# A change to a kernel

A Trainium2 kernel in raw Bass. Each change is traced through the code before it is run; then its result is given, and at the end why.

## The inputs

From the reference program:

~~~python
kernel_name = 'mk_gnn_resnorm_d1_gnn_r16_9d0d69'
_drawn_inputs = setup_inputs
def setup_inputs(seed: int=0):
    np.random.seed(seed)
    _w = jnp.asarray
    def _rec_inputs():
        import jax
        import jax.numpy as jnp
        _gk = jax.random.key(seed)
        x = -0.0003713 + 1 * jax.random.normal(jax.random.fold_in(_gk, 1), (6250, 256), jnp.float32)
        src = jax.random.randint(jax.random.fold_in(_gk, 2), (100000,), 0, 6250, jnp.int32)
        dst = jax.random.randint(jax.random.fold_in(_gk, 3), (100000,), 0, 6250, jnp.int32)
        _o = jnp.argsort(dst, stable=True)
        src = src[_o]
        dst = dst[_o]
        return (x, src, dst)
    x, src, dst = _rec_inputs()
    def _L0_gnn_setup():
        import jax, jax.numpy as jnp
        import numpy as np
        N_NODES = 3125
        def _gcn_layer(h_in, W, b, src, dst, norm_edge, n_nodes):
            h = h_in @ W
            msg = h[src] * norm_edge[:, None]
            agg = jax.ops.segment_sum(msg, dst, num_segments=n_nodes)
            return agg + b
        key = jax.random.key(seed)
        ks = jax.random.split(key, 8)
        n, c_in, c_out = (N_NODES, 256, 256)
        hid = 2 * c_out
        E = 50000
        x = jax.random.normal(ks[0], (n, c_in), dtype=jnp.float32)
        edge_index = jax.random.randint(ks[1], (2, E), 0, n, dtype=jnp.int64)
        def glorot(k, fan_in, fan_out):
            s = jnp.sqrt(6.0 / (fan_in + fan_out)).astype(jnp.float32)
            return jax.random.uniform(k, (fan_in, fan_out), jnp.float32, -s, s)
        return {'x': x, 'edge_index': edge_index, 'W1': glorot(ks[2], c_in, hid), 'b1': jnp.zeros((hid,), jnp.float32), 'W2': glorot(ks[3], hid, hid), 'b2': jnp.zeros((hid,), jnp.float32), 'W3': glorot(ks[4], hid, c_out), 'b3': jnp.zeros((c_out,), jnp.float32)}
    _L0_gnn_all = _L0_gnn_setup()
    _L0_gnn_in = {k: v for k, v in _L0_gnn_all.items() if k in ('W1', 'b1', 'W2', 'b2', 'W3', 'b3')}
    del _L0_gnn_all
    return {'x': x, 'src': src, 'dst': dst, 'L0_gnn_W1': _L0_gnn_in['W1'], 'L0_gnn_b1': _L0_gnn_in['b1'], 'L0_gnn_W2': _L0_gnn_in['W2'], 'L0_gnn_b2': _L0_gnn_in['b2'], 'L0_gnn_W3': _L0_gnn_in['W3'], 'L0_gnn_b3': _L0_gnn_in['b3']}
def setup_inputs(seed=0):
    import zlib
    import numpy as np
    out = dict(_drawn_inputs(seed))
    spreads = {'L0_gnn_b1': (0.0, 0.267), 'L0_gnn_b2': (0.0, 0.1), 'L0_gnn_b3': (0.0, 0.1)}
    factors = {'L0_gnn_W1': 8.0}
    for name, (base, spread) in spreads.items():
        noise = np.random.default_rng([zlib.crc32(name.encode()), seed]).standard_normal(out[name].shape)
        drawn = base * np.exp(spread * noise) if base else spread * noise
        out[name] = jnp.asarray(drawn.astype(out[name].dtype))
    for name, factor in factors.items():
        out[name] = (out[name] * factor).astype(out[name].dtype)
    return out
~~~

## The kernel

This version passes the check below. Parts that the changes do not touch are left out, as marked.

~~~python
from contextlib import ExitStack
import concourse.bass as bass
from concourse import mybir
from concourse.alu_op_type import AluOpType as ALU
F32 = mybir.dt.float32
BF16 = mybir.dt.bfloat16
I32 = mybir.dt.int32
ACT = mybir.ActivationFunctionType
AX = mybir.AxisListType
P = 128
SLOTS = 18
FRONT = 9
# ... lines 13 to 19 stand in the diff
    N, C = x.shape
    E = src.shape[0]
    HID = W1.shape[1]
    T = -(-N // P)
    LAST = N - (T - 1) * P
    CH = -(-E // P)
    RA = -(-CH // P)
    COLS = RA * P
    WHOLE = E // P
    REST = E - WHOLE * P
    SWEEP = -(-CH // SLOTS)
    KC, KH = C // P, HID // P
    WIDTH = [C, HID, C]
# ... lines 33 to 38 stand in the diff
    with ctx:
        def sb(name, shape, dt=F32):
            return ctx.enter_context(nc.sbuf_tensor(name, shape, dt))
        def sem(name):
            return ctx.enter_context(nc.semaphore(name))
        table = [nc.dram_tensor(f"table{i}", (T * P, w), F32).ap() for i, w in enumerate(WIDTH)]
# ... lines 45 to 58 stand in the diff
        ident = sb("ident", [P, P])
# ... lines 60 to 75 stand in the diff
        bad = sb("bad", [1, 3])
        base_i = sb("base_i", [1, T + 1], I32)
        need_i = sb("need_i", [1, T], I32)
        slot0_i = sb("slot0_i", [1, T + 1], I32)
        general_i = sb("general_i", [1, 1], I32)
        w1 = sb("w1", [P, KC, HID])
        w2 = sb("w2", [P, KH, HID])
        w3 = sb("w3", [P, KH, C])
        b1T = sb("b1T", [P, KH])
        b2T = sb("b2T", [P, KH])
# ... lines 86 to 92 stand in the diff
        agg = sb("agg", [P, HID])
        aggT = sb("aggT", [P, HID])
        hT = sb("hT", [P, HID])
        made = sb("made", [P, HID])
        res = sb("res", [P, C])
        y1 = sb("y1", [P, C])
        y2 = sb("y2", [P, C])
        y3 = sb("y3", [P, C])
        stats = sb("stats", [P, 6])
        mv = sb("mv", [P, 2])
        sd = sb("sd", [P, 1])
        rstd = sb("rstd", [P, 1])
        ps_acc = ctx.enter_context(nc.psum_tensor("ps_acc", [P, HID], F32))
        ps_T = ctx.enter_context(nc.psum_tensor("ps_T", [P, HID], F32))
        ps_h = ctx.enter_context(nc.psum_tensor("ps_h", [P, HID], F32))
        ps_o = ctx.enter_context(nc.psum_tensor("ps_o", [P, HID], F32))
# ... lines 109 to 115 stand in the diff
        ident_done = sem("ident_done")
# ... lines 117 to 130 stand in the diff
        dve_step = sem("dve_step")
        front_idx = sem("front_idx")
        back_idx = sem("back_idx")
        front_ready = sem("front_ready")
        back_ready = sem("back_ready")
        landed = [sem(f"landed{g}") for g in range(len(GROUPS))]
        opened = sem("opened")
        front_used = sem("front_used")
        window_done = sem("window_done")
        sum_taken = sem("sum_taken")
        own_in = sem("own_in")
        res_in = sem("res_in")
        acc_used = sem("acc_used")
        agg_ready = sem("agg_ready")
        turned = sem("turned")
        aggT_ready = sem("aggT_ready")
        h_done = sem("h_done")
        hT_ready = sem("hT_ready")
        o_done = sem("o_done")
        made_ready = sem("made_ready")
        made_free = sem("made_free")
        stored = sem("stored")
        y_step = sem("y_step")
        var_ready = sem("var_ready")
        sd_ready = sem("sd_ready")
        y_ready = sem("y_ready")
        y3_free = sem("y3_free")
        y_stored = sem("y_stored")
        block = ctx.enter_context(nc.Block())
        def nth(phase, t):
            return phase * T + t
        def nth_window(phase, t, per, w):
# ... lines 163 to 169 stand in the diff
                             of[shift:cut[0]].rearrange("(a q p) -> q a p", q=P, p=P)).then_inc(edges_in, 16)
                sp.dma_start(to[0:q, RA - 1, :],
                             of[cut[0]:cut[1]].rearrange("(q p) -> q p", p=P)).then_inc(edges_in, 16)
                sp.dma_start(to[q:q + 1, RA - 1, 0:REST - shift],
                             of[cut[1]:E].rearrange("(q p) -> q p", q=1)).then_inc(edges_in, 16)
# ... lines 175 to 183 stand in the diff
                sp.dma_start(xs[:, lo_t:lo_t + n, :],
# ... lines 185 to 191 stand in the diff
                for phase in range(3):
                    width = WIDTH[phase]
                    if phase == 0:
                        sp.wait_ge(table0_out, 16 * XSTEPS)
                    else:
                        sp.wait_ge(stored, 16 * T * phase)
                    def own_rows(t):
                        sp.wait_ge(acc_used, nth(phase, t) + 1)
                        sp.dma_start(acc[:, 0:width], table[phase][bass.ds(t * P, P), :]).then_inc(own_in, 16)
                    def store(t):
                        sp.wait_ge(made_ready, nth(phase, t) + 1)
                        w = WIDTH[phase + 1]
                        sp.dma_start(table[phase + 1][bass.ds(t * P, P), :], made[:, 0:w]).then_inc(stored, 16)
                        sp.wait_ge(stored, 16 * nth(phase, t) + 16)
                        sp.sem_inc(made_free, 1)
                    def residual(t, n):
                        if not isinstance(t, int) or t > 0:
                            sp.wait_ge(y_step, 2 * t - 1)
                        sp.dma_start(res[0:n, :], x[bass.ds(t * P, n), :]).then_inc(res_in, 16)
                    def result(t, n):
                        sp.wait_ge(y_ready, t + 1)
                        sp.dma_start(out[bass.ds(t * P, n), :], y3[0:n, :]).then_inc(y_stored, 16)
                        sp.wait_ge(y_stored, 16 * t + 16)
                        sp.sem_inc(y3_free, 1)
                    own_rows(0)
                    if phase < 2:
                        with sp.Fori(1, T) as t:
                            own_rows(t)
                            store(t - 1)
                        store(T - 1)
                    else:
                        residual(0, P)
                        with sp.Fori(1, T - 1) as t:
                            own_rows(t)
                            residual(t, P)
                            result(t - 1, P)
                        own_rows(T - 1)
                        residual(T - 1, LAST)
                        result(T - 2, P)
                        result(T - 1, LAST)
                sp.wait_ge(stored, 16 * 2 * T)
                sp.wait_ge(y_stored, 16 * T)
            sp.wait_ge(control_done, 1)
            general = sp.value_load(general_i[0:1, 0:1], min_val=0, max_val=1)
            with sp.If(general == 0):
                phases(1)
            with sp.Else():
# ... lines 239 to 246 stand in the diff
                    out=rows[:, k, 0:WIDTH[phase]], out_offset=None, in_=table[phase][:, :],
                    in_offset=bass.IndirectOffsetOnAxis(ap=idx[:, k:k + 1], axis=0)).then_inc(landed[g], 16)
            def gather_if(need, phase, k, at_least):
                g = next(i for i, s in enumerate(GROUPS) if k in s)
                with pool.If(need >= at_least):
                    gather(phase, k)
                with pool.Else():
                    pool.inc_swdge_sem([landed[g]], [16])
            def window(phase, v, need):
                pool.wait_ge(front_idx, v + 1)
                pool.sem_inc(pool_step, 1)
                if need is None:
                    gather(phase, 0)
                else:
                    gather_if(need, phase, 0, SLOTS)
                for k in range(1, FRONT):
                    gather(phase, k)
                pool.wait_ge(back_idx, v + 1)
                pool.sem_inc(pool_step, 1)
                for k in range(FRONT, SLOTS):
                    if need is None or k < SURE:
                        gather(phase, k)
                    else:
                        gather_if(need, phase, k, k)
            def phases(per):
                for phase in range(3):
                    if phase == 0:
                        pool.wait_ge(table0_out, 16 * XSTEPS)
                    else:
                        pool.wait_ge(stored, 16 * T * phase)
                    pool.sem_inc(pool_step, 1)
                    with pool.Fori(0, T) as t:
                        if per == 1:
                            need = pool.value_load(need_i[0:1, bass.ds(t, 1)], min_val=0, max_val=99)
                            window(phase, nth_window(phase, t, per, 0), need)
                        else:
                            with pool.Fori(0, per) as w:
                                window(phase, nth_window(phase, t, per, w), None)
            pool.wait_ge(control_done, 1)
            general = pool.value_load(general_i[0:1, 0:1], min_val=0, max_val=1)
            with pool.If(general == 0):
                phases(1)
            with pool.Else():
                phases(SWEEP)
        @block.vector
        def _(v_):
            v = nc.vector
            done = [0]
            def step(ins):
# ... lines 296 to 343 stand in the diff
            v.tensor_scalar(odd[:, 0, :], moved[:, :], float(FRONT), None, ALU.is_lt)
            step(v.tensor_scalar(odd[:, 1, :], moved[:, :], float(SLOTS - 1), None, ALU.is_gt))
            step(v.tensor_reduce(bad[:, 0:1], odd[:, :, :].rearrange("p a b -> p (a b)"), AX.X, ALU.add))
            step(v.tensor_tensor(bad[:, 1:2], bad[:, 0:1], ctl[:, T + 1:T + 2], ALU.add))
            step(v.tensor_scalar(bad[:, 2:3], bad[:, 1:2], 0.0, None, ALU.is_gt))
            v.tensor_copy(general_i[:, :], bad[:, 2:3])
            v.tensor_copy(base_i[:, :], ctl[:, 0:T + 1])
            v.tensor_copy(need_i[:, 1:T], moved[:, 1:T])
            v.memset(need_i[:, 0:1], 99)
# ... lines 353 to 367 stand in the diff
                else:
                    v_.wait_ge(opened, n + 1)
                k = part * FRONT
                v.tensor_copy(idx[:, k:k + FRONT], srcT[:, bass.ds(base + k, FRONT)]).then_inc((front_idx, back_idx)[part], 1)
                v.tensor_tensor(sel[:, k:k + FRONT, :],
                                ids[:, bass.ds(t * P, P)].unsqueeze(1).broadcast_to([P, FRONT, P]),
                                dstT[:, bass.ds(base + k, FRONT)].unsqueeze(2).broadcast_to([P, FRONT, P]),
                                ALU.is_equal).then_inc((front_ready, back_ready)[part], 1)
            def take_sum(phase, n, tile, first):
                v_.wait_ge(window_done, n + 1)
                if first:
                    v_.wait_ge(own_in, 16 * (tile + 1))
                w = WIDTH[phase]
                v.tensor_tensor(acc[:, 0:w], ps_acc[:, 0:w], acc[:, 0:w], ALU.add).then_inc(sum_taken, 1)
            def finish(t, taken):
                v_.wait_ge(sum_taken, taken)
                v.scalar_tensor_tensor(y1[:, :], acc[:, 0:C], dinv[:, bass.ds(t, 1)], b3b[:, :], ALU.mult, ALU.add).then_inc(acc_used, 1)
                v_.wait_ge(acc_used, nth(2, t) + 2)
                v_.wait_ge(res_in, 16 * (t + 1))
                v.scalar_tensor_tensor(y2[:, :], y1[:, :], 0.0, res[:, :], ALU.max, ALU.add).then_inc(y_step, 1)
                v_.wait_ge(y_step, 2 * t + 1)
                v.bn_stats(stats[:, :], y2[:, :]).then_inc(y_step, 1)
                v_.wait_ge(y_step, 2 * t + 2)
                v_.sem_inc(dve_step, 1)
                v.bn_aggr(mv[:, :], stats[:, :]).then_inc(var_ready, 1)
                v_.wait_ge(sd_ready, t + 1)
                v.reciprocal(rstd[:, :], sd[:, :]).then_inc(var_ready, 1)
                v_.wait_ge(var_ready, 2 * t + 2)
                v_.wait_ge(y3_free, t + 1)
                v.tensor_scalar(y3[:, :], y2[:, :], mv[:, 0:1], rstd[:, 0:1], ALU.subtract, ALU.mult).then_inc(y_ready, 1)
            def base_of(t):
                return v_.value_load(base_i[0:1, bass.ds(t, 1)], min_val=0, max_val=CH - 1)
            def one_window():
                for phase in range(3):
                    base = base_of(0)
                    prepare(nth(phase, 0), 0, base, 0)
                    prepare(nth(phase, 0), 0, base, 1)
                    with v_.Fori(1, T) as t:
                        n = nth(phase, t)
                        base = base_of(t)
                        prepare(n, t, base, 0)
                        take_sum(phase, n - 1, n - 1, True)
                        prepare(n, t, base, 1)
                        if phase == 2:
                            finish(t - 1, n + 1)
                    n = nth(phase, T)
                    take_sum(phase, n - 1, n - 1, True)
                    if phase == 2:
                        finish(T - 1, n + 1)
            def sweeps():
                for phase in range(3):
                    with v_.Fori(0, T) as t:
                        tile = nth(phase, t)
                        def one(w, first):
                            n = nth_window(phase, t, SWEEP, w)
                            prepare(n, t, w * SLOTS, 0)
                            prepare(n, t, w * SLOTS, 1)
                            v_.wait_ge(sum_taken, n + 1)
                            take_sum(phase, n, tile, first)
                        one(0, True)
                        with v_.Fori(1, SWEEP) as w:
                            one(w, False)
                        if phase == 2:
                            finish(t, (tile + 1) * SWEEP + 1)
            general = v_.value_load(general_i[0:1, 0:1], min_val=0, max_val=1)
            with v_.If(general == 0):
                one_window()
            with v_.Else():
# ... lines 436 to 441 stand in the diff
            act.dma_start(b3b[:, :], b3.rearrange("(a c) -> a c", a=1).broadcast_to([P, C])).then_inc(weights_in, 16)
# ... lines 443 to 453 stand in the diff
                act.wait_ge(sum_taken, (n + 1) * per + 1)
                act.sem_inc(act_step, 1)
                nc.scalar.activation(agg[:, 0:w], acc[:, 0:w], ACT.Copy, scale=dinv[:, bass.ds(t, 1)]).then_inc(agg_ready, 1)
                act.wait_ge(agg_ready, n + 1)
                act.sem_inc(acc_used, 1)
            def relu_T(ps, bias, n, sem_, at):
                for m in range(KH):
                    ins = nc.scalar.activation(hT[:, m * P:(m + 1) * P], ps[:, m * P:(m + 1) * P], ACT.Relu,
                                               bias=bias[:, m:m + 1])
                ins.then_inc(hT_ready, 1)
            def tile(phase, t, per):
                n = nth(phase, t)
                scale(phase, t, per)
                act.wait_ge(turned, n + 1)
                if phase == 0:
                    nc.scalar.activation(aggT[:, 0:C], ps_T[:, 0:C], ACT.Copy).then_inc(aggT_ready, 1)
                    act.wait_ge(h_done, t + 1)
                    relu_T(ps_h, b1T, n, h_done, t)
                else:
                    relu_T(ps_T, b2T, n, turned, n)
                w = WIDTH[phase + 1]
                act.wait_ge(o_done, n + 1)
                act.wait_ge(made_free, n + 1)
                act.sem_inc(act_step, 1)
                nc.scalar.activation(made[:, 0:w], ps_o[:, 0:w], ACT.Copy, scale=dinv[:, bass.ds(t, 1)]).then_inc(made_ready, 1)
            def deviation(t):
                act.wait_ge(var_ready, 2 * t + 1)
                nc.scalar.activation(sd[:, :], mv[:, 1:2], ACT.Sqrt, bias=eps[:, 0:1]).then_inc(sd_ready, 1)
            def phases(per):
                for phase in range(2):
                    with act.Fori(0, T) as t:
                        tile(phase, t, per)
                with act.Fori(0, T) as t:
                    deviation(t)
            act.wait_ge(control_done, 1)
            general = act.value_load(general_i[0:1, 0:1], min_val=0, max_val=1)
            with act.If(general == 0):
                phases(1)
            with act.Else():
                phases(SWEEP)
        @block.tensor
        def _(pe):
            mm = nc.tensor.matmul
            pe.sem_inc(hot_used, 2)
# ... lines 498 to 519 stand in the diff
            pe.wait_ge(weights_in, 16 * 6)
            def slots(phase, n, ks, first, need=None):
                w = WIDTH[phase]
                for k in ks:
                    for g, s in enumerate(GROUPS):
                        if k == next(o for o in ORDER if o in s):
                            pe.wait_ge(landed[g], 16 * len(s) * (n + 1))
                    if k == 0:
                        pe.wait_ge(front_ready, n + 1)
                        pe.wait_ge(sum_taken, n + 1)
                    if k == FRONT:
                        pe.wait_ge(back_ready, n + 1)
                    if need is not None and k >= SURE:
                        with pe.If(need >= k):
                            mm(ps_acc[:, 0:w], sel[:, k, :], rows[:, k, 0:w], start=False, stop=False)
                        continue
                    ins = mm(ps_acc[:, 0:w], sel[:, k, :], first if k == 0 else rows[:, k, 0:w],
                             start=(k == 0), stop=(k == ORDER[-1]))
                    if k == 0:
                        ins.then_inc(opened, 1)
                    if k == FRONT - 1:
                        ins.then_inc(front_used, 1)
                    if k == ORDER[-1]:
                        ins.then_inc(window_done, 1)
            def turn(phase, t):
                n = nth(phase, t)
                pe.wait_ge(agg_ready, n + 1)
                for m in range(WIDTH[phase] // P):
                    ins = nc.tensor.transpose(ps_T[:, m * P:(m + 1) * P], agg[:, m * P:(m + 1) * P], ident[:, :])
                ins.then_inc(turned, 1)
            def hidden(t):
                pe.wait_ge(aggT_ready, t + 1)
                for m in range(KH):
                    for k in range(KC):
                        ins = mm(ps_h[:, m * P:(m + 1) * P], w1[:, k, m * P:(m + 1) * P], aggT[:, k * P:(k + 1) * P],
                                 start=(k == 0), stop=(k == KC - 1))
                ins.then_inc(h_done, 1)
            def product(phase, t):
                n = nth(phase, t)
                w = WIDTH[phase + 1]
                wt = w2 if phase == 0 else w3
                pe.wait_ge(hT_ready, n + 1)
                for m in range(KH):
                    ins = mm(ps_o[:, 0:w], hT[:, m * P:(m + 1) * P], wt[:, m, :], start=(m == 0), stop=(m == KH - 1))
                ins.then_inc(o_done, 1)
            def one_window():
                for phase in range(3):
                    def first_rows(t):
                        at = pe.value_load(slot0_i[0:1, bass.ds(t, 1)], min_val=0, max_val=SLOTS - 1)
                        return rows[:, bass.ds(at, 1), 0:WIDTH[phase]].rearrange("p a w -> p (a w)")
                    slots(phase, nth(phase, 0), ORDER, rows[:, 0, 0:WIDTH[phase]])
                    with pe.Fori(1, T) as t:
                        n = nth(phase, t)
                        slots(phase, n, ORDER[0:5], first_rows(t))
                        if phase < 2:
                            turn(phase, t - 1)
                        slots(phase, n, ORDER[5:9], None)
                        if phase == 0:
                            hidden(t - 1)
                        need = pe.value_load(need_i[0:1, bass.ds(t, 1)], min_val=0, max_val=99)
                        slots(phase, n, ORDER[9:13], None)
                        if phase == 0:
                            product(phase, t - 1)
                        slots(phase, n, ORDER[13:], None, need)
                        if phase == 1:
                            product(phase, t - 1)
                    if phase < 2:
                        turn(phase, T - 1)
                        if phase == 0:
                            hidden(T - 1)
                        product(phase, T - 1)
            def sweeps():
                for phase in range(3):
                    with pe.Fori(0, T) as t:
                        with pe.Fori(0, SWEEP) as w:
                            slots(phase, nth_window(phase, t, SWEEP, w), ORDER, rows[:, 0, 0:WIDTH[phase]])
                        if phase < 2:
                            turn(phase, t)
                            if phase == 0:
                                hidden(t)
# ... lines 600 to 605 left out
_INS = ['x', 'src', 'dst', 'L0_gnn_W1', 'L0_gnn_b1', 'L0_gnn_W2', 'L0_gnn_b2', 'L0_gnn_W3', 'L0_gnn_b3']
# ... lines 607 to 621 left out
~~~

## The check

Each version is built for the chip and then run in the instruction-level simulator with its race detector on. The run must end, and the outputs must be finite and agree with the reference within bounds. A version can fail by a data race, a semaphore race, a deadlock, NaN or inf, wrong values, a read of memory that it has not written, or a refusal by the build. The simulator fills memory that was never written with NaN and refuses most reads of bytes that still belong to an earlier tile.

## Change 1, to the kernel above

~~~diff
--- before.py
+++ after.py
@@ -13,7 +13,10 @@
 GROUPS = [range(0, 1), range(1, 3), range(3, 6), range(6, 9), range(9, 12), range(12, 15), range(15, 18)]
 SURE = 16
 ORDER = [*range(0, SURE - 1), *range(SURE, SLOTS), SURE - 1]
-HOT = 17
+HOT_DVE = 22
+HOT_ACT = 4
+HOT_POOL = 7
+HOT = HOT_DVE + HOT_ACT + HOT_POOL
 BIG = 1 << 20
 LN_EPS = 1e-5
 def gnn_program(nc, x, src, dst, W1, b1, W2, b2, W3, b3, out):
@@ -33,6 +36,8 @@
     HSTEPS = -(-CH // (2 * HOT))
     XG = 7
     XSTEPS = T // XG
+    X_BY = [(0, 1), (0, 2), (1, 1), (0, 3), (1, 2), (0, 4), (1, 3)]
+    assert len(X_BY) == XSTEPS
     assert SWEEP * SLOTS <= COLS and CH + SLOTS <= COLS and 2 * HSTEPS * HOT <= COLS
     assert XG * XSTEPS == T and 1 < REST and 0 < LAST < P
     ctx = ExitStack()
@@ -45,14 +50,20 @@
         raw_src = sb("raw_src", [P, RA, P], I32)
         raw_dst = sb("raw_dst", [P, RA, P], I32)
         raw_next = sb("raw_next", [P, RA, P], I32)
-        src_f = sb("src_f", [P, RA, P])
-        dst_f = sb("dst_f", [P, RA, P])
         srcT = sb("srcT", [P, COLS], I32)
-        dstT = sb("dstT", [P, COLS])
-        dst_i = sb("dst_i", [P, COLS], I32)
-        part_i = raw_src[:, :, :].rearrange("p a b -> p (a b)")
+        dstT = sb("dstT", [P, COLS], I32)
         lo = sb("lo", [P, COLS], BF16)
         hi = sb("hi", [P, COLS], BF16)
+        rows = sb("rows", [P, SLOTS, HID])
+        dst_f = rows[:, 0:2, :].rearrange("p a b -> p (a b)")[:, 0:COLS]
+        src_f = rows[:, 2:4, :].rearrange("p a b -> p (a b)")[:, 0:COLS]
+        lo_i = rows[:, 4:6, :].rearrange("p a b -> p (a b)")[:, 0:COLS].bitcast(I32)
+        hi_i = rows[:, 6:8, :].rearrange("p a b -> p (a b)")[:, 0:COLS].bitcast(I32)
+        steps = rows[:, 8:11, :].rearrange("p a b -> p (a b)")[:, 0:P * HOT_DVE // 2].bitcast(BF16).rearrange(
+            "p (j c) -> p j c", j=P)
+        viol = rows[:, 11:13, :].rearrange("p a b -> p (a b)")[:, 0:COLS]
+        before = rows[:, 13, 0:(T + 1) * RA].rearrange("p (t a) -> p t a", a=RA)
+        few = sb("few", [P, P], I32)
         ids = sb("ids", [P, T * P], I32)
         row_i = sb("row_i", [P, 1], I32)
         row_f = sb("row_f", [P, 1])
@@ -60,16 +71,17 @@
         ones = sb("ones", [P, P])
         zeros = sb("zeros", [P, P], BF16)
         steps_f = sb("steps_f", [P, P], BF16)
-        steps = sb("steps", [P, P, HOT], BF16)
-        hot = [sb(f"hot{i}", [P, P + T, HOT], BF16) for i in range(2)]
+        hot_v = [sb(f"hot_v{i}", [P, P + T, HOT_DVE], BF16) for i in range(2)]
+        hot_a = [sb(f"hot_a{i}", [P, HOT_ACT, P + T], BF16) for i in range(2)]
+        hot_p = [sb(f"hot_p{i}", [P, HOT_POOL, P + T], BF16) for i in range(2)]
+        away = sb("away", [P, HOT_ACT, P + T], BF16)
+        cols = sb("cols", [P, 2, HOT_POOL])
         deg = sb("deg", [P, T])
         root = sb("root", [P, T])
         dinv = sb("dinv", [P, T])
         ends = sb("ends", [P, RA])
         firsts = sb("firsts", [P, T + 1])
-        before = sb("before", [P, T + 1, RA])
         counts = sb("counts", [P, T + 2])
-        viol = sb("viol", [P, RA, P], BF16)
         ctl = sb("ctl", [1, T + 2])
         moved = sb("moved", [1, T])
         odd = sb("odd", [1, 2, T])
@@ -86,7 +98,6 @@
         b3b = sb("b3b", [P, C])
         eps = sb("eps", [P, 1])
         xs = sb("xs", [P, T, C])
-        rows = sb("rows", [P, SLOTS, HID])
         idx = sb("idx", [P, SLOTS], I32)
         sel = sb("sel", [P, SLOTS, P])
         acc = sb("acc", [P, HID])
@@ -109,7 +120,19 @@
         ps_e = [ctx.enter_context(nc.psum_tensor(f"ps_e{i}", [P, 512], F32)) for i in range(2)]
         ps_d = ctx.enter_context(nc.psum_tensor("ps_d", [P, 512], F32))
         cleared = sem("cleared")
-        edges_in = sem("edges_in")
+        dst_in = sem("dst_in")
+        next_in = sem("next_in")
+        src_in = sem("src_in")
+        dst_float = sem("dst_float")
+        src_float = sem("src_float")
+        src_turned = sem("src_turned")
+        src_kept = sem("src_kept")
+        split_i = sem("split_i")
+        split_done = sem("split_done")
+        steps_done = sem("steps_done")
+        away_done = sem("away_done")
+        cols_done = sem("cols_done")
+        ones_done = sem("ones_done")
         weights_in = sem("weights_in")
         x_in = sem("x_in")
         iota_done = sem("iota_done")
@@ -117,14 +140,17 @@
         dve = sem("dve")
         edge_turned = sem("edge_turned")
         edge_kept = sem("edge_kept")
-        hot_made = sem("hot_made")
+        hot_made_v = sem("hot_made_v")
+        hot_made_a = sem("hot_made_a")
+        hot_made_p = sem("hot_made_p")
         hot_used = sem("hot_used")
         deg_done = sem("deg_done")
         counts_done = sem("counts_done")
         counts_in = sem("counts_in")
         root_done = sem("root_done")
         control_done = sem("control_done")
-        x_scaled = sem("x_scaled")
+        dinv_done = sem("dinv_done")
+        x_scaled = [sem("x_scaled_v"), sem("x_scaled_a")]
         table0_out = sem("table0_out")
         pool_step = sem("pool_step")
         act_step = sem("act_step")
@@ -163,7 +189,7 @@
             return (phase * T + t) * per + w
         @block.sync
         def _(sp):
-            def edge_loads(to, of, shift):
+            def edge_loads(to, of, shift, edges_in):
                 cut = [(RA - 1) * P * P + shift, WHOLE * P + shift]
                 q = WHOLE - (RA - 1) * P
                 sp.dma_start(to[:, 0:RA - 1, :],
@@ -175,9 +201,12 @@
             sp.sem_inc(made_free, 1)
             sp.sem_inc(y3_free, 1)
             sp.wait_ge(cleared, 1)
-            edge_loads(raw_dst, dst, 0)
-            edge_loads(raw_next, dst, 1)
-            edge_loads(raw_src, src, 0)
+            edge_loads(raw_dst, dst, 0, dst_in)
+            sp.wait_ge(cleared, 2)
+            edge_loads(raw_src, src, 0, src_in)
+            sp.wait_ge(cleared, 3)
+            edge_loads(raw_next, dst, 1, next_in)
+            sp.wait_ge(cleared, 4)
             for g in range(XSTEPS):
                 lo_t, hi_t = g * XG, (g + 1) * XG
                 n = hi_t - lo_t - (g == XSTEPS - 1)
@@ -185,7 +214,8 @@
                              x[lo_t * P:(lo_t + n) * P, :].rearrange("(t p) c -> p t c", p=P)).then_inc(x_in, 16)
             sp.dma_start(xs[0:LAST, T - 1, :], x[(T - 1) * P:N, :]).then_inc(x_in, 16)
             for g in range(XSTEPS):
-                sp.wait_ge(x_scaled, g + 1)
+                by, nth_of = X_BY[g]
+                sp.wait_ge(x_scaled[by], nth_of)
                 sp.dma_start(table[0][g * XG * P:(g + 1) * XG * P, :].rearrange("(t p) c -> p t c", p=P),
                              xs[:, g * XG:(g + 1) * XG, :]).then_inc(table0_out, 16)
             def phases(per):
@@ -239,8 +269,25 @@
                 phases(SWEEP)
         @block.gpsimd
         def _(pool):
+            nc.gpsimd.iota(few[:, :], pattern=[[1, P]], base=0, channel_multiplier=0).then_inc(iota_done, 1)
+            nc.gpsimd.iota(row_i[:, :], pattern=[[0, 1]], base=0, channel_multiplier=1).then_inc(iota_done, 1)
             nc.gpsimd.iota(ids[:, :], pattern=[[1, T * P]], base=0, channel_multiplier=0).then_inc(iota_done, 1)
-            nc.gpsimd.iota(row_i[:, :], pattern=[[0, 1]], base=0, channel_multiplier=1).then_inc(iota_done, 1)
+            pool.wait_ge(steps_done, 1)
+            pool.wait_ge(split_done, 2)
+            with pool.Fori(0, HSTEPS) as i:
+                for b in range(2):
+                    pool.wait_ge(hot_used, 2 * i + b + 1)
+                    pool.sem_inc(pool_step, 1)
+                    c0 = (2 * i + b) * HOT + HOT_DVE + HOT_ACT
+                    nc.gpsimd.tensor_copy(cols[:, 0, :], lo[:, bass.ds(c0, HOT_POOL)])
+                    nc.gpsimd.tensor_copy(cols[:, 1, :], hi[:, bass.ds(c0, HOT_POOL)]).then_inc(cols_done, 1)
+                    pool.wait_ge(cols_done, 2 * i + b + 1)
+                    pool.sem_inc(pool_step, 1)
+                    for c in range(HOT_POOL):
+                        nc.gpsimd.tensor_scalar(hot_p[b][:, c, 0:P], steps_f[:, :], cols[:, 0, c:c + 1], None, ALU.is_equal)
+                        last = nc.gpsimd.tensor_scalar(hot_p[b][:, c, P:P + T], steps_f[:, 0:T], cols[:, 1, c:c + 1],
+                                                       None, ALU.is_equal)
+                    last.then_inc(hot_made_p, 1)
             def gather(phase, k):
                 g = next(i for i, s in enumerate(GROUPS) if k in s)
                 pool.indirect_dma_start(
@@ -296,48 +343,59 @@
                 done[0] += 1
                 ins.then_inc(dve, 1)
                 v_.wait_ge(dve, done[0])
-            v.memset(raw_dst[:, RA - 1, :], -1)
-            v.memset(raw_next[:, RA - 1, :], BIG)
-            v.memset(xs[:, T - 1, :], 0.0)
+            v.memset(raw_dst[:, RA - 1, :], -1).then_inc(cleared, 1)
             v.memset(raw_src[:, RA - 1, :], 0).then_inc(cleared, 1)
+            v.memset(raw_next[:, RA - 1, :], BIG).then_inc(cleared, 1)
+            v.memset(xs[:, T - 1, :], 0.0).then_inc(cleared, 1)
             v.memset(ones[:, :], 1.0)
-            v.memset(zeros[:, :], 0.0)
             v.memset(eps[:, :], LN_EPS)
+            v.memset(zeros[:, :], 0.0).then_inc(ones_done, 1)
             v_.wait_ge(iota_done, 2)
             step(v.tensor_copy(row_f[:, :], row_i[:, :]))
-            v.tensor_scalar(ident[:, :], ids[:, 0:P], row_f[:, 0:1], None, ALU.is_equal).then_inc(ident_done, 1)
-            step(v.tensor_copy(steps_f[:, :], ids[:, 0:P]))
-            step(v.tensor_copy(steps[:, :, :], steps_f[:, :].unsqueeze(2).broadcast_to([P, P, HOT])))
-            v_.wait_ge(edges_in, 16 * 9)
-            v.tensor_copy(dst_f[:, :, :], raw_dst[:, :, :]).then_inc(edge_kept, 1)
-            v.tensor_copy(src_f[:, :, :], raw_src[:, :, :]).then_inc(edge_kept, 1)
-            for n in range(2 * RA):
-                v_.wait_ge(edge_turned, n + 1)
-                to = dstT if n < RA else srcT
-                a = n % RA
-                v.tensor_copy(to[:, a * P:(a + 1) * P], ps_e[n % 2][:, 0:P]).then_inc(edge_kept, 1)
-            v_.wait_ge(edge_kept, 2 + 2 * RA)
-            step(v.tensor_copy(dst_i[:, :], dstT[:, :]))
-            step(v.tensor_scalar(part_i, dst_i[:, :], 127, None, ALU.bitwise_and))
-            step(v.tensor_copy(lo[:, :], part_i))
-            step(v.tensor_scalar(part_i, dst_i[:, :], 7, None, ALU.arith_shift_right))
-            step(v.tensor_copy(hi[:, :], part_i))
+            v.tensor_scalar(ident[:, :], few[:, :], row_f[:, 0:1], None, ALU.is_equal).then_inc(ident_done, 1)
+            step(v.tensor_copy(steps_f[:, :], few[:, :]))
+            v.tensor_copy(steps[:, :, :], steps_f[:, :].unsqueeze(2).broadcast_to([P, P, HOT_DVE])).then_inc(steps_done, 1)
+            v_.wait_ge(dst_in, 16 * 3)
+            v.tensor_copy(dst_f, raw_dst[:, :, :].rearrange("p a b -> p (a b)")).then_inc(dst_float, 1)
+            for a in range(RA):
+                v_.wait_ge(edge_turned, a + 1)
+                v.tensor_copy(dstT[:, a * P:(a + 1) * P], ps_e[a % 2][:, 0:P]).then_inc(edge_kept, 1)
+            v_.wait_ge(edge_kept, RA)
+            v.tensor_scalar(lo_i, dstT[:, :], P - 1, None, ALU.bitwise_and).then_inc(split_i, 1)
+            step(v.tensor_scalar(hi_i, dstT[:, :], P.bit_length() - 1, None, ALU.arith_shift_right))
+            v.tensor_copy(hi[:, :], hi_i).then_inc(split_done, 1)
+            v_.wait_ge(split_done, 2)
+            v_.wait_ge(steps_done, 1)
             with v_.Fori(0, HSTEPS) as i:
                 for b in range(2):
                     v_.wait_ge(hot_used, 2 * i + b + 1)
                     c0 = (2 * i + b) * HOT
-                    v.tensor_tensor(hot[b][:, 0:P, :], steps[:, :, :],
-                                    lo[:, bass.ds(c0, HOT)].unsqueeze(1).broadcast_to([P, P, HOT]), ALU.is_equal)
-                    v.tensor_tensor(hot[b][:, P:P + T, :], steps[:, 0:T, :],
-                                    hi[:, bass.ds(c0, HOT)].unsqueeze(1).broadcast_to([P, T, HOT]),
-                                    ALU.is_equal).then_inc(hot_made, 1)
-            v.tensor_scalar(firsts[:, :], ids[:, 0:T + 1], float(P), None, ALU.mult)
+                    v.tensor_tensor(hot_v[b][:, 0:P, :], steps[:, :, :],
+                                    lo[:, bass.ds(c0, HOT_DVE)].unsqueeze(1).broadcast_to([P, P, HOT_DVE]), ALU.is_equal)
+                    v.tensor_tensor(hot_v[b][:, P:P + T, :], steps[:, 0:T, :],
+                                    hi[:, bass.ds(c0, HOT_DVE)].unsqueeze(1).broadcast_to([P, T, HOT_DVE]),
+                                    ALU.is_equal).then_inc(hot_made_v, 1)
+            v_.wait_ge(deg_done, 1)
+            v.tensor_scalar(deg[:, :], ps_d[:, 0:T], 1.0, None, ALU.add).then_inc(deg_done, 1)
+            v_.wait_ge(root_done, 1)
+            v.reciprocal(dinv[:, :], root[:, :]).then_inc(dinv_done, 1)
+            v_.wait_ge(dinv_done, 1)
+            v_.wait_ge(x_in, 16 * (XSTEPS + 1))
+            for g in range(XSTEPS):
+                if X_BY[g][0] == 0:
+                    t0 = g * XG
+                    v.tensor_tensor(xs[:, t0:t0 + XG, :], xs[:, t0:t0 + XG, :],
+                                    dinv[:, t0:t0 + XG].unsqueeze(2).broadcast_to([P, XG, C]),
+                                    ALU.mult).then_inc(x_scaled[0], 1)
+            v_.wait_ge(next_in, 16 * 3)
+            v.tensor_scalar(firsts[:, :], few[:, 0:T + 1], float(P), None, ALU.mult)
             step(v.tensor_copy(ends[:, :], raw_next[:, :, P - 2]))
-            step(v.tensor_tensor(before[:, :, :], ends[:, :].unsqueeze(1).broadcast_to([P, T + 1, RA]),
+            step(v.tensor_tensor(before, ends[:, :].unsqueeze(1).broadcast_to([P, T + 1, RA]),
                                  firsts[:, :].unsqueeze(2).broadcast_to([P, T + 1, RA]), ALU.is_lt))
-            step(v.tensor_reduce(counts[:, 0:T + 1], before[:, :, :], AX.X, ALU.add))
-            step(v.tensor_tensor(viol[:, :, :], raw_dst[:, :, :], raw_next[:, :, :], ALU.is_gt))
-            v.tensor_reduce(counts[:, T + 1:T + 2], viol[:, :, :].rearrange("p a b -> p (a b)"), AX.X, ALU.add).then_inc(counts_in, 1)
+            step(v.tensor_reduce(counts[:, 0:T + 1], before, AX.X, ALU.add))
+            step(v.tensor_tensor(viol, raw_dst[:, :, :].rearrange("p a b -> p (a b)"),
+                                 raw_next[:, :, :].rearrange("p a b -> p (a b)"), ALU.is_gt))
+            v.tensor_reduce(counts[:, T + 1:T + 2], viol, AX.X, ALU.add).then_inc(counts_in, 1)
             v_.wait_ge(counts_done, 1)
             step(v.tensor_copy(ctl[:, :], ps_T[0:1, 0:T + 2]))
             step(v.tensor_tensor(moved[:, :], ctl[:, 1:T + 1], ctl[:, 0:T], ALU.subtract))
@@ -353,15 +411,8 @@
             v.tensor_copy(slot0_i[:, 1:T + 1], moved[:, :])
             v.memset(slot0_i[:, 0:1], 0).then_inc(control_done, 1)
             v_.wait_ge(control_done, 1)
-            v_.wait_ge(deg_done, 1)
-            v.tensor_scalar(deg[:, :], ps_d[:, 0:T], 1.0, None, ALU.add).then_inc(deg_done, 1)
-            v_.wait_ge(root_done, 1)
-            step(v.reciprocal(dinv[:, :], root[:, :]))
-            for g in range(XSTEPS):
-                v_.wait_ge(x_in, 16 * (XSTEPS + 1))
-                t0 = g * XG
-                v.tensor_tensor(xs[:, t0:t0 + XG, :], xs[:, t0:t0 + XG, :],
-                                dinv[:, t0:t0 + XG].unsqueeze(2).broadcast_to([P, XG, C]), ALU.mult).then_inc(x_scaled, 1)
+            v_.wait_ge(iota_done, 3)
+            v_.wait_ge(src_kept, RA)
             def prepare(n, t, base, part):
                 if part == 0:
                     v_.wait_ge(front_used, n + 1)
@@ -436,6 +487,11 @@
                 sweeps()
         @block.scalar
         def _(act):
+            act.wait_ge(src_in, 16 * 3)
+            nc.scalar.activation(src_f, raw_src[:, :, :].rearrange("p a b -> p (a b)"), ACT.Copy).then_inc(src_float, 1)
+            act.wait_ge(split_i, 1)
+            nc.scalar.activation(lo[:, :], lo_i, ACT.Copy).then_inc(split_done, 1)
+            act.wait_ge(next_in, 16 * 3)
             act.dma_start(w1[:, :, :], W1.rearrange("(k p) n -> p k n", p=P)).then_inc(weights_in, 16)
             act.dma_start(w2[:, :, :], W2.rearrange("(k p) n -> p k n", p=P)).then_inc(weights_in, 16)
             act.dma_start(w3[:, :, :], W3.rearrange("(k p) n -> p k n", p=P)).then_inc(weights_in, 16)
@@ -443,11 +499,34 @@
             with nc.allow_non_contiguous_dma(reason="two bias vectors, one value to a partition"):
                 act.dma_start(b1T[:, :], b1.rearrange("(m p) -> p m", p=P)).then_inc(weights_in, 16)
                 act.dma_start(b2T[:, :], b2.rearrange("(m p) -> p m", p=P)).then_inc(weights_in, 16)
+            act.wait_ge(split_done, 2)
+            act.wait_ge(steps_done, 1)
+            with act.Fori(0, HSTEPS) as i:
+                for b in range(2):
+                    c0 = (2 * i + b) * HOT + HOT_DVE
+                    for c in range(HOT_ACT):
+                        nc.scalar.activation(away[:, c, 0:P], steps_f[:, :], ACT.Abs, bias=lo[:, bass.ds(c0 + c, 1)], scale=-1.0)
+                        last = nc.scalar.activation(away[:, c, P:P + T], steps_f[:, 0:T], ACT.Abs,
+                                                    bias=hi[:, bass.ds(c0 + c, 1)], scale=-1.0)
+                    last.then_inc(away_done, 1)
+                    act.wait_ge(away_done, 2 * i + b + 1)
+                    act.wait_ge(hot_used, 2 * i + b + 1)
+                    nc.scalar.activation(hot_a[b][:, :, :], away[:, :, :], ACT.Relu, bias=ones[:, 0:1],
+                                         scale=-1.0).then_inc(hot_made_a, 1)
             act.wait_ge(deg_done, 2)
             nc.scalar.activation(root[:, :], deg[:, :], ACT.Sqrt).then_inc(root_done, 1)
+            act.wait_ge(dinv_done, 1)
+            act.wait_ge(x_in, 16 * (XSTEPS + 1))
+            for g in range(XSTEPS):
+                if X_BY[g][0] == 1:
+                    for t in range(g * XG, (g + 1) * XG):
+                        ins = nc.scalar.activation(xs[:, t, :], xs[:, t, :], ACT.Copy, scale=dinv[:, t:t + 1])
+                    ins.then_inc(x_scaled[1], 1)
+            for a in range(RA):
+                act.wait_ge(src_turned, a + 1)
+                nc.scalar.activation(srcT[:, a * P:(a + 1) * P], ps_e[a % 2][:, 0:P], ACT.Copy).then_inc(src_kept, 1)
             act.sem_inc(acc_used, 1)
             act.wait_ge(weights_in, 16 * 6)
-            act.wait_ge(dve, 1)
             def scale(phase, t, per):
                 n = nth(phase, t)
                 w = WIDTH[phase]
@@ -498,22 +577,33 @@
             pe.sem_inc(front_used, 1)
             pe.sem_inc(sum_taken, 1)
             pe.wait_ge(ident_done, 1)
-            for n in range(2 * RA):
-                if n % RA == 0:
-                    pe.wait_ge(edge_kept, 1 + (n >= RA))
-                if n >= 2:
-                    pe.wait_ge(edge_kept, 2 + n - 1)
-                of = dst_f if n < RA else src_f
-                nc.tensor.transpose(ps_e[n % 2][:, 0:P], of[:, n % RA, :], ident[:, :]).then_inc(edge_turned, 1)
+            def turn_edges(of, floated, turned_, kept):
+                pe.wait_ge(floated, 1)
+                for a in range(RA):
+                    if a >= 2:
+                        pe.wait_ge(kept, a - 1)
+                    nc.tensor.transpose(ps_e[a % 2][:, 0:P], of[:, a * P:(a + 1) * P], ident[:, :]).then_inc(turned_, 1)
+            turn_edges(dst_f, dst_float, edge_turned, edge_kept)
+            pe.wait_ge(ones_done, 1)
             mm(ps_d[:, 0:T], zeros[:, :], zeros[:, 0:T], start=True, stop=False, skip_group_check=True)
             with pe.Fori(0, HSTEPS) as i:
                 for b in range(2):
-                    pe.wait_ge(hot_made, 2 * i + b + 1)
-                    for c in range(HOT):
-                        last = mm(ps_d[:, 0:T], hot[b][:, 0:P, c], hot[b][:, P:P + T, c], start=False, stop=False,
-                                  skip_group_check=True)
+                    n = 2 * i + b + 1
+                    def add(place, tile):
+                        return mm(ps_d[:, 0:T], place, tile, start=False, stop=False, skip_group_check=True)
+                    pe.wait_ge(hot_made_v, n)
+                    for c in range(HOT_DVE):
+                        add(hot_v[b][:, 0:P, c], hot_v[b][:, P:P + T, c])
+                    pe.wait_ge(hot_made_a, n)
+                    for c in range(HOT_ACT):
+                        add(hot_a[b][:, c, 0:P], hot_a[b][:, c, P:P + T])
+                    pe.wait_ge(hot_made_p, n)
+                    for c in range(HOT_POOL):
+                        last = add(hot_p[b][:, c, 0:P], hot_p[b][:, c, P:P + T])
                     last.then_inc(hot_used, 1)
             mm(ps_d[:, 0:T], zeros[:, :], zeros[:, 0:T], start=False, stop=True, skip_group_check=True).then_inc(deg_done, 1)
+            pe.wait_ge(edge_kept, RA)
+            turn_edges(src_f, src_float, src_turned, src_kept)
             pe.wait_ge(counts_in, 1)
             mm(ps_T[:, 0:T + 2], ones[:, :], counts[:, :], start=True, stop=True).then_inc(counts_done, 1)
             pe.wait_ge(control_done, 1)
~~~

### Trace

1. The diff, hunk by hunk.
 - Constants: `HOT` 17 becomes 22+4+7 = 33; `X_BY` is new, with 7 pairs.
 - SBUF: `dst_f`, `src_f`, `lo_i`, `hi_i`, `steps`, `viol` and `before` become views of `rows`. `dstT` becomes I32, `dst_i` and `part_i` go, and `few`, `hot_v`, `hot_a`, `hot_p`, `away` and `cols` are new.
 - Semaphores: `edges_in`, `hot_made` and `x_scaled` are split; others are added.
 - SP: loads are staged on `cleared` 1 to 4, and table stores wait by `X_BY`.
 - Pool: three iotas and a one-hot loop. DVE: reordered prologue. ACT: casts `src`, splits `lo`, makes one-hots, scales three x groups and evacuates `srcT`. PE: two edge-turn groups, one-hot products from three sources.

2. Shapes. N=6250 gives T=49 and LAST=106. E=100000 gives CH=782, RA=7, COLS=896, WHOLE=781, REST=32. HSTEPS = ceil(782/66) = 12, and 2·12·33 = 792 ≤ 896, so the assert holds. Views: slots 0:2, 2:4, 4:6, 6:8 and 11:13 hold 1024 words each, cut to 896. `steps` takes 128·22/2 = 1408 of 1536 words, which is 2816 bf16 = 128×22. `before` takes 50·7 = 350 of 512. The views are disjoint. Removed buffers (30332 bytes with the old hots) exceed added ones (25348), so space shrinks. The new `steps` view depends on `.bitcast(BF16)` halving the element size; nothing printed contradicts it.

3. Loads. DVE issues the memsets of `raw_dst`, `raw_src`, `raw_next` and `xs`, each incrementing `cleared`. SP waits 1, 2, 3, 4 in that same order, each before the loads of that buffer. The engine is strict FIFO, so each count names one memset. Each `edge_loads` has three DMAs, 48 in all, and the readers wait `16 * 3`. `x_in` gets 7+1 DMAs, and both scalers wait 128. Closed.

4. Is `iota_done` ≥ 2 still enough for DVE? The first two iotas are now `few` and `row_i`, which are what DVE reads before step `firsts`. `ids` is third, and `v_.wait_ge(iota_done, 3)` precedes `prepare`, its only reader. `few[:, 0:T + 1]` needs 50 of 128 columns. Closed.

5. Edge turn. PE waits `dst_float`, and writes `ps_e[0]`, `ps_e[1]` freely. At a=2 it waits `edge_kept` 1 (copy 0 finished), at a=6 it waits 5 (copy 4 finished, same bank). The source group starts after `edge_kept` ≥ 7, so both banks are drained; then ACT's `src_kept` plays the same part. ACT reads bank a%2 while PE may write only the other. No bank is shared between engines in flight.

6. Split. `dstT` now holds integers converted from exact fp32. Pads are -1: `-1 & 127` = 127 and `-1 >> 7` = -1. `P.bit_length() - 1` is 7. `lo_i` is released to ACT by `split_i`, `hi_i` is waited by `step`. `split_done` has exactly two increments, one from ACT and one from DVE, and every waiter asks for 2, so neither alone meets it. Pool, ACT and DVE all ask it before the loops.

7. One-hot values. On ACT, `away` = |lo − j|, integers up to 127, exact in bf16; `Relu(1 − away)` is 1 only on equality. With hi = -1, away = j+1 ≥ 1, giving 0, so pads in columns 782 to 791 count nothing. Batch n covers 33n..33n+21 (DVE), +22..+25 (ACT), +26..+32 (Pool). Batch 0 is 0–32, batch 12 is 396–428, batch 23 is 759–791. Every edge is counted once.
 ACT's bias is a bf16 `lo[:, bass.ds(c0 + c, 1)]` column. Is that legal? The Trainium skill says ACTIVATE takes per-partition SBUF pointers for bias, but does not say which dtype for ScalarE. A 2-byte start is element-aligned. Nothing forbids it, but this remains a risk of refusal.

8. Buffer reuse. PE adds 2 to `hot_used`, then 1 per batch. Batch 0 waits 1, batch 1 waits 2, batch 2 waits 3 (batch 0 consumed), batch 23 waits 24 (batch 21 consumed, same buffer). All three makers use that count, and the increment is on the last of the 33 matmuls, after PE waited all three `hot_made_*`. The Trainium skill states that matmuls complete in program order.

9. Could ACT overwrite `away` while its own Relu still reads it? Batch n+1's Abs follows the Relu on one queue. The Relu is earlier in a strict FIFO, and its reads of each position run before the later instruction's write. The raw read-after-write is guarded by `away_done` ≥ n+1. `cols` on Pool is similar: the next copy overwrites after the scalar ops read it. Each Q7 core serves its own 16 partitions in order, so no other core's bytes are involved; the read after write waits `cols_done`. Pool touches no PSUM.

10. `ones[:, 0:1]` on ACT: DVE memsets it before the instruction incrementing `steps_done`, which ACT waits. The removed `act.wait_ge(dve, 1)` guarded `eps`, which is covered by the same `steps_done`. PE waits `ones_done` on the `zeros` memset, after `ones`.

11. Degree and scaling. `deg_done` reaches 1 from PE and 2 from DVE; ACT's root waits 2. `dinv_done` gates both scalers. DVE scales g=0,1,3,5, reaching 1,2,3,4; ACT scales 2,4,6, reaching 1,2,3. SP waits match `X_BY` entry by entry. ACT group 6 covers tile 48; its memset is ordered through `cleared` 4 and the loads.

12. Deadlock? DVE waits `counts_done`, which PE gives after the source turn, which at a=2 needs ACT's `src_kept`, which follows ACT's scaling, which needs `dinv_done` and `x_in`. DVE gives `dinv_done` before `counts_in`. The chain ends. Early on, PE's loop needs Pool, ACT and DVE, none of which waits on anything later than `split_done`, `steps_done`, `hot_used`, or, for ACT, `next_in`.

13. Do gathers into `rows` overwrite a live view? The first gather waits `front_idx` 1. DVE gives that after `v_.wait_ge(src_kept, RA)`, so ACT's copies, and thus PE's reads of `src_f`, are over. `dst_f` readers ended by `edge_kept`, `lo_i` and `hi_i` by `split_done`, `steps`, `viol` and `before` on DVE earlier. `front_idx` covers the views. `srcT` is read only after the same wait.

14. `sel` compares int32 `ids` with int32 `dstT`; values up to 6271 are exact in the fp32 ALU, and pads of -1 match nothing. `viol` as fp32 and `before` keep their sums.

15. Weighing. No fault was found in ordering, counting or values. The riskiest new access is the gathers over the `rows` views, closed by `v_.wait_ge(src_kept, RA)` ahead of `front_idx`. What remains are operand forms not settled on the page: the bf16 bias pointer on ScalarE and the size-changing bitcast, either of which would be a build refusal. A pass is the forecast.

Verdict before the run: it passes the check (chance of passing: 77 in 100).

### Result

The version failed with a data race.

~~~text
RaceCondition: Single-core race (core 0)
WRITE(cols) without proper synchronization with prior op READ(cols) which is Pool instruction #12, but this WRITE is only synchronized with Pool instructions through #10.
Prior Instruction I-417 :  PL TensorScalarPtr out=[dt.bfloat16@hot_p0_set:[[1239, 128], [1, 128]]] in=[dt.bfloat16@steps_f_set:[[128, 128], [1, 128]], dt.float32@cols_set:[[14, 128], [1, 1]]] op0=AluOpType.is_equal reverse0=False op1=AluOpType.bypass reverse1=False apply_transpose=False is_tensor_scalar_addr=False is_scalar_tensor_tensor=False is_tensor_tensor_scan=False negate_second_output=False 
Current Instruction I-435 :  PL TensorCopy out=[dt.float32@cols_set:[[14, 128], [1, 7]]] in=[dt.bfloat16@lo_set:R[Pool_tmp_442][[896, 128], [1, 7]]] 
~~~

## Trying a fix

I-417, Pool instruction #12, builds `hot_p0` and reads one `cols` value per partition. I-435 copies seven `lo` values into `cols`; it is batch 1's first copy. Pool has waited on `cols_done` 1, which covers batch 0's copies but not the scalar operations after them. `hot_used` 2 adds nothing: PE grants that count up front. The change set this off by giving both batches the single `cols`; step 9 relied on queue order. A repair that keeps one `cols` must order each copy after the previous batch's last reader, whose `hot_made_p` count is `2 * i + b`. Waiting there keeps one buffer, where doubling `cols` would add another. ACT's `away` has the same shape: the next `ACT.Abs` overwrites what `ACT.Relu` reads, with no wait on `hot_made_a`. It gets the matching wait.

~~~diff
--- before.py
+++ after.py
@@ -277,4 +277,5 @@
             with pool.Fori(0, HSTEPS) as i:
                 for b in range(2):
+                    pool.wait_ge(hot_made_p, 2 * i + b)
                     pool.wait_ge(hot_used, 2 * i + b + 1)
                     pool.sem_inc(pool_step, 1)
@@ -505,4 +506,6 @@
                 for b in range(2):
                     c0 = (2 * i + b) * HOT + HOT_DVE
+                    act.wait_ge(hot_made_a, 2 * i + b)
+                    act.sem_inc(act_step, 1)
                     for c in range(HOT_ACT):
                         nc.scalar.activation(away[:, c, 0:P], steps_f[:, :], ACT.Abs, bias=lo[:, bass.ds(c0 + c, 1)], scale=-1.0)
~~~

Batch 0 waits for 0, and batch n for the n increments its own engine has already queued, so neither wait can deadlock. Every reader of `cols` and `away` is then finished before the next writer. No buffer grows, and `act_step` has no printed waiter. The remaining risk is a fault that the first race hid, in the later scaling, source turn or gathers over `rows`; their printed waits appear closed. Chance of passing: 82 in 100.

The patched version passed the check.

The run confirms that a wait on `hot_made_p` ahead of the copies ends the reported race, and the check found no other fault in the patched version. Whether a report on `away` was hidden behind the first is open, since the same patch adds the ACT wait. The patched version was not run on a chip. The patch supplies the order that the checker asked for and keeps one `cols` buffer; a chip did not need that order, for the reason given below. It gives up any overlap of a batch's copies with the previous batch's readers. No message asked for the ACT wait, and no run tested it alone.

## Why change 1 failed

The rule comes from the message: the checker does not take program order on Pool as ordering a write after an earlier read. It wants a wait whose count covers the reader's completion. The increment may sit on a later Pool compute instruction: the patch relies on the one on `last`, while I-417 itself, whose output is 128 wide, is not a `last` and increments nothing. Before the change, Pool made no one-hots and there was no `cols` to rewrite; DVE wrote `hot` straight from `steps`, `lo` and `hi`.

On a chip this is checker only by the GPSIMD skill page: a core starts the next instruction after finishing its share. All operands here start at partition 0, so each core meets only its own bytes. Not run on a chip.

The trace in hindsight. Step 9 went wrong. It met the exact pair and closed it with "Each Q7 core serves its own 16 partitions in order". That argument fits the chip, but it was assumed to satisfy the race detector, which asks for a semaphore. Printed code showed the gap: `last.then_inc(hot_made_p, 1)` reaches Pool only through PE's `hot_used`. Step 8 counted those very values for the double-buffered `hot_p` but did not carry them to the single-buffered `cols`.

Step 9 also closed `away` by FIFO, without a wait on the previous Relu. The patched version adds one, so whether the checker would have reported `away` was not run. Step 15's "No fault was found in ordering" falls with step 9. The build refusals that it feared, over the bf16 bias pointer and the size-changing bitcast, did not come. The space sums of step 2 recount correctly.

To carry over. When a change rewrites a scratch buffer that earlier instructions read, check that a wait before the rewrite covers the last of those reads. A two-deep credit such as `hot_used` covers only the batch before last, and queue order alone did not satisfy this checker.
